# A change to a kernel

A Trainium2 kernel in raw Bass. Each change is traced through the code before it is run; then its result is given, and at the end why.

## The inputs

From the reference program:

~~~python
kernel_name = 'mk_gnn_preln_d4_gnn_r32_7f8534'
~~~

The reference program's inputs, by name, type and shape:

~~~text
x: float32 [3125, 256]
src: int32 [50000]
dst: int32 [50000]
edge_weight: float32 [50000]
L0_gnn_eps: float32 [1]
L0_gnn_W1: float32 [256, 256]
L0_gnn_b1: float32 [256]
L0_gnn_g1: float32 [256]
L0_gnn_be1: float32 [256]
L0_gnn_W2: float32 [256, 256]
L0_gnn_b2: float32 [256]
L0_gnn_g2: float32 [256]
L0_gnn_be2: float32 [256]
L1_gnn_W1: float32 [256, 256]
L1_gnn_b1: float32 [256]
L1_gnn_W2: float32 [512, 256]
L1_gnn_b2: float32 [256]
L1_gnn_Wl: float32 [512, 256]
L1_gnn_bl: float32 [256]
L1_gnn_root_idx: int32 [128]
L2_gnn_W: float32 [256, 256]
L2_gnn_b: float32 [256]
L3_gnn_W1: float32 [256, 1024]
L3_gnn_att_src1: float32 [4, 256]
L3_gnn_att_dst1: float32 [4, 256]
L3_gnn_b1: float32 [1024]
L3_gnn_gn_w: float32 [1024]
L3_gnn_gn_b: float32 [1024]
L3_gnn_gn_ms: float32 [1024]
L3_gnn_W2: float32 [1024, 256]
L3_gnn_att_src2: float32 [1, 256]
L3_gnn_att_dst2: float32 [1, 256]
L3_gnn_b2: float32 [256]
~~~

## The kernel

This version passes the check below. Parts that the changes do not touch are left out, as marked.

~~~python
from contextlib import ExitStack
import concourse.bass as bass
from concourse import mybir
ALU = mybir.AluOpType
ACT = mybir.ActivationFunctionType
F32 = mybir.dt.float32
BF16 = mybir.dt.bfloat16
I32 = mybir.dt.int32
U32 = mybir.dt.uint32
U16 = mybir.dt.uint16
AX_X = mybir.AxisListType.X
N = 3125
Q = 125
NB = N // Q
D = 256
KT = D // 128
E = 50000
EC = E // Q
HEADS = 4
WIDE = HEADS * D
CT = WIDE // 128
ROWS = NB * 128
SC = 8
NSC = EC // SC
EA = 4
ECC = EC // EA
ZQ = 4
ZR = 25
KB = SC // 4
TRASH = ROWS * N
HALF = [(0, 13), (13, 12)]
COLS = [nj * Q for j0, nj in HALF]
CHUNKS = [[(0, 4 * Q), (4 * Q, 4 * Q), (8 * Q, 4 * Q), (12 * Q, Q)], [(0, 4 * Q), (4 * Q, 4 * Q), (8 * Q, 4 * Q)]]
MGROUPS = [[(0, 4), (4, 4), (8, 4), (12, 1)], [(0, 4), (4, 4), (8, 4)]]
PAIRS_OF = [[(b, min(2, nj - b)) for b in range(0, nj, 2)] for j0, nj in HALF]
SIZES = [4, 4, 4, 4, 4, 2, 2, 1]
PG = [(sum(SIZES[:g]), SIZES[g]) for g in range(len(SIZES))]
PARTS = 5
PB = NB // PARTS
PW = PB * Q
LCHUNKS = [(0, 3 * Q), (3 * Q, 2 * Q)]
PUNITS = [(g, part) for g in range(len(SIZES)) for part in range(PARTS)]
LAYERS = 6
TS = 3
CS = 3
STEPS = 2 * HEADS
LCR = 6
HCR = 6
TR = 4
YR = 6
LATER = 2
LN_EPS = 1e-5
BN_EPS = 1e-5
ROUND = 12582912.0
CREDIT = 2
class Chain:
    def __init__(self, eng, sem):
        self.eng, self.sem, self.n, self.iv, self.per = eng, sem, 0, None, 0
    def value(self):
        return self.n if self.iv is None else self.iv * self.per + self.n
    def mark(self, ins):
        self.n += 1
        ins.then_inc(self.sem, 1)
    def join(self, but=0):
        self.eng.wait_ge(self.sem, self.value() - but)
    def __call__(self, ins):
        self.mark(ins)
        self.join()
    def loop(self, trips, per):
        with self.eng.Fori(0, trips) as iv:
            n0 = self.n
            self.iv, self.per = iv, per
            yield iv
            assert self.n - n0 == per, (self.n - n0, per)
        self.iv = None
        self.n = n0 + per * trips
def gnn_stack(nc, x, src, dst, edge_weight, eps0, W01, b01, g01, be01, W02, b02, g02, be02,
              W11, b11, W12, b12, Wl1, bl1, root_idx, W2, b2, W31, as31, ad31, b31, gnw, gnb, gnms,
              W32, as32, ad32, b32, out):
    with ExitStack() as ctx:
        sems = {}
        def S(name):
            if name not in sems:
                sems[name] = ctx.enter_context(nc.semaphore(name))
            return sems[name]
        def sb(name, shape, dt=F32):
            return ctx.enter_context(nc.sbuf_tensor(name, shape, dt))
        pairs = nc.dram_tensor("pairs", (TRASH + SC * 128, 2), F32, kind="Internal").ap()
        wt_d = nc.dram_tensor("wt_d", (NB, 128, N), F32, kind="Internal").ap()
        ct_d = nc.dram_tensor("ct_d", (NB, 128, N), U16, kind="Internal").ap()
        uv_d = [nc.dram_tensor(f"uv{s}_d", (HEADS + 1, 2, COLS[s]), F32, kind="Internal").ap() for s in range(2)]
        wide_d = nc.dram_tensor("wide_d", (128, CT, N), F32, kind="Internal").ap()
        x_d = nc.dram_tensor("x_d", (Q, NB * D), F32, kind="Internal").ap()
        pair_rows = pairs[0:TRASH, :].rearrange("(i p c) t -> i p c t", p=128, c=N)
        X = sb("X", [128, NB, D])
        H = sb("H", [128, NB, D])
        B = sb("B", [128, NB * D])
        Fb = sb("Fb", [128, KT * N])
        R = sb("R", [128, 4 * N])
        PT = sb("PT", [128, 4 * 4 * Q])
        Bn = B[:, :].rearrange("p (j f) -> p j f", f=D)
        F = Fb[:, :].rearrange("p (k n) -> p k n", k=KT)
        G = R[:, 0:2 * N].rearrange("p (k n) -> p k n", k=KT)
        Xf, Hf = [t[:, :, :].rearrange("p j f -> p (j f)") for t in (X, H)]
        LW = COLS[0]
        HW = LW // 2 + 1
        PR = [R[:, s * 8 * PW:(s + 1) * 8 * PW].rearrange("p (m n t) -> p m n t", m=4, t=2) for s in range(2)]
        WSTF = [R[:, 16 * PW:20 * PW], B[:, 2816:2816 + 4 * PW]]
        CSTF = [PT[:, 0:2 * PW], B[:, 0:2 * PW]]
        WST = [t.rearrange("p (b c) -> p b c", b=PB) for t in WSTF]
        CST = [t.bitcast(U16).rearrange("p (b c) -> p b c", b=PB) for t in CSTF]
        aggL = R[:, 0:2 * LW].rearrange("p (k c) -> p k c", k=KT)
        C16 = [R[:, 2 * LW + s * HW:2 * LW + (s + 1) * HW].bitcast(U16) for s in range(CS)]
        TL = [R[:, 2 * N + s * LW:2 * N + (s + 1) * LW] for s in range(TS)]
# ... lines 115 to 118 left out
        LC = [R[:, TR * LW + s * HW:TR * LW + (s + 1) * HW].bitcast(U16) for s in range(LCR)]
        TT = [R[:, s * LW:(s + 1) * LW] for s in range(TR)]
        UV = [[t[:, 0:2 * LW], t[:, 2 * LW:2 * N]] for t in (Hf, B)]
        LCH = [B[:, s * HW:(s + 1) * HW].bitcast(U16) for s in range(HCR)]
# ... lines 123 to 131 left out
        NYC = len(CHUNKS[0]) + len(CHUNKS[1])
# ... lines 133 to 135 left out
        den_of = [denB if k % 2 else (PT[:, 0:LW] if k % 4 else Xf[:, 2 * LW:3 * LW]) for k in range(STEPS)]\
# ... lines 137 to 143 left out
        ident = sb("ident", [128, 128])
        ones = sb("ones", [128, 128])
# ... lines 146 to 167 left out
        dcol = sb("dcol", [128, HALF[0][1]])
# ... lines 169 to 175 left out
        CW = EA * Q
# ... lines 177 to 203 left out
        W = SC * Q
        TRI = R[0:Q, M0:M0 + CW]
        TW = [R[0:Q, M0 + CW + i * (W // 2):M0 + CW + (i + 1) * (W // 2)].bitcast(BF16) for i in range(SC)]
# ... lines 207 to 209 left out
        ps = ctx.enter_context(nc.psum_tensor("ps", [128, 8, 512], F32))
        block = ctx.enter_context(nc.Block())
        NCH = [(n0, min(4 * Q, N - n0)) for n0 in range(0, N, 4 * Q)]
        JP = [(j, min(2, NB - j)) for j in range(0, NB, 2)]
        CB = [(j, min(4, NB - j)) for j in range(0, NB, 4)]
        QG = [(k, j, nj) for j, nj in CB for k in range(KT)]
        WSLOT = [(c % 2) * 4096 if c < len(NCH) - 1 else 8192 for c in range(len(NCH))]
        WSEM = [f"wide_in{c % 2}" if c < len(NCH) - 1 else "wide_in_last" for c in range(len(NCH))]
        NL0, NTR = 4 * len(PUNITS), PB * len(PUNITS)
        def items(k):
            layer, h = divmod(k, 2)
            if layer:
                return [("out", b0, nb) for b0, nb in PAIRS_OF[h]]
            nc_ = len(CHUNKS[h])
            seq = []
            for c in range(nc_ + 1):
                if c < nc_:
                    seq += [("mid", c, co) for co in range(KT)]
                if c:
                    seq += [("bn", b0, nb) for b0, nb in PAIRS_OF[h] if 4 * (c - 1) <= b0 < 4 * c]
            return seq
        AUX = [("w2T", None)] + [("root1", None), ("rootr1", None)]
        PLAN = [[[] for j in range(NB)] for k in range(LAYERS + 1)]
        PLAN[0][NB - 1] = [1]
        PLAN[1][0] = [2]
        for k in range(LAYERS):
            at = 1 if k + 1 < 4 else 2
            for it in items(k):
                AUX.append((it, k))
                PLAN[k + 1][min(at, NB - 1)].append(len(AUX) - 1)
                at += 1
            if k == 1:
                AUX.append(("rootr2", None))
                PLAN[2][at].append(len(AUX) - 1)
        NAUX = len(AUX)
        MID = {}
# ... lines 246 to 248 left out
        FIRST = [min(i for i, (it, kk) in enumerate(AUX) if kk == k) for k in range(LAYERS)]
        LAST = [max(i for i, (it, kk) in enumerate(AUX) if kk == k) for k in range(LAYERS)]
        EVA = [sum(4 if i % 2 == 0 else 3 for i in range(k)) for k in range(LAYERS + 1)]
        EVD = [3 * k for k in range(LAYERS + 1)]
# ... lines 253 to 259 left out
        def bank_of(f, c):
            return (f * 3 + c, 0) if c < 3 else (6, f * Q)
        def ev_acts(k):
            return 4 if k % 2 == 0 else 3
        def results(k):
            half = k % 2
            if k >= STEPS:
                return 1 + len(PAIRS_OF[half])
            return 1 + 3 * len(CHUNKS[half]) + (len(MGROUPS[half]) + 1 if k < STEPS - 2 else 0)
        PRE = [len(MGROUPS[0]) + 1, len(MGROUPS[1]) + 1]
        aux0 = [sum(PRE) + sum(results(i) for i in range(k)) for k in range(STEPS)]
        pre2 = aux0[-1] + results(STEPS - 1)
        aux0 += [pre2 + sum(PRE), pre2 + sum(PRE) + results(STEPS)]
        YN = STEPS // 2 * KT * NYC
        def yn(k, c, co):
            return (k // 2) * KT * NYC + (k % 2) * KT * len(CHUNKS[0]) + c * KT + co
        EVS = [7, 6]
        ev0 = [sum(EVS[i % 2] for i in range(k)) for k in range(STEPS + 3)]
        LNP = [(0, 0, NB), (1, 0, NB)] + [(l,) + HALF[h] for l in (2, 3) for h in range(2)]
        LNAT = 9
        def lnpart(l, half):
            return l if l < 2 else 2 * l - 2 + half
        NCHH = [(HALF[h][0] * Q + o, w) for h in range(2) for o, w in CHUNKS[h]]
        colb = sb("colb", [128, 2 * KT])
        @block.sync
        def _(sp):
            sp.dma_start(dst_i, dst.rearrange("(c k) -> c k", k=CW)).then_inc(S("dst_in"), 16)
            sp.dma_start(src_i, src.rearrange("(c k) -> c k", k=CW)).then_inc(S("src_in"), 16)
            sp.dma_start(wgt_c, edge_weight.rearrange("(c k) -> c k", k=CW)).then_inc(S("wgt_in"), 16)
            sp.dma_start(X[0:Q, :, :], x.rearrange("(j p) f -> p j f", p=Q)).then_inc(S("x_in"), 16)
            sp.wait_ge(S("zero_made"), 1)
            flat = pairs[0:TRASH, :].rearrange("(i p r c) t -> i p r (c t)", p=128, r=ZR, c=N // ZR)
# ... lines 292 to 294 left out
            for i in range(NB + ZQ):
                if i >= ZQ:
                    sp.wait_ge(S(f"zeroed{i % ZQ}"), 16 * (i // ZQ))
                    sp.sem_inc(S("zero_ok"), 1)
                if i < NB:
                    sp.dma_start(flat[i], zero).then_inc(S(f"zeroed{i % ZQ}"), 16)
# ... lines 301 to 319 left out
            def pair_load(i):
                g, part = PUNITS[i]
                j0, nb = PG[g]
                if part == 0:
                    windows = sp.value_load(rneed[0:1, g:g + 1], min_val=1, max_val=NSC)
                    sp.wait_ge(S("rounds_done"), windows)
                    sp.sem_inc(S("pairs_begun"), 1)
                if i >= 2:
                    sp.wait_ge(S("l0_pe"), 4 * (i - 1))
# ... lines 329 to 351 left out
            for q in range(4 * NB, 6 * NB):
                k, j = divmod(q, NB)
                c0, w = HALF[k % 2][0] * Q, COLS[k % 2]
                n = q - 4 * NB
                if n >= CS:
                    sp.wait_ge(S("cast"), n - CS + 1)
                sp.dma_start(C16[n % CS][:, 0:w], ct_d[j, :, c0:c0 + w]).then_inc(S(f"c16_in{n % CS}"), 16)
            def lc_load(r, j, half):
                sp.dma_start(LC[r % LCR][:, 0:COLS[half]], ct_d[j, :, HALF[half][0] * Q:HALF[half][0] * Q + COLS[half]])\
                    .then_inc(S(f"lc_in{r % LCR}"), 16)
            def uv_rows(n, row, half, set_):
                nj = HALF[half][1]
                sp.wait_ge(S("uvr_made"), n + 1)
                sp.dma_start(uv_d[half][row].rearrange("t (j q) -> (t j) q", q=Q), uvr[0:2 * nj, :])\
                    .then_inc(S("uv_out"), 16)
                sp.wait_ge(S("uv_out"), 16 * (n + 1))
                sp.dma_start(UV[set_][half], uv_d[half][row].rearrange("t c -> (t c)").partition_broadcast(128))\
                    .then_inc(S(f"uv_in{half}"), 16)
            def y_store(k, c, co):
                n = yn(k, c, co)
                o, w = CHUNKS[k % 2][c]
                o += HALF[k % 2][0] * Q
                sp.wait_ge(S("y_made"), n + 1)
                sp.dma_start(wide_d[:, (k // 2) * KT + co, o:o + w], yT[:, n % YR, 0:w]).then_inc(S(f"y_out{n % YR}"), 16)
            def result_out(p, i):
                y0 = 1 + len(CHUNKS[p % 2])
                if y0 <= i < y0 + 2 * len(CHUNKS[p % 2]):
                    y_store(p, (i - y0) // KT, (i - y0) % KT)
                if i == results(p) - 1 and p < STEPS - 2:
                    uv_rows(p + 2, p // 2 + 1, p % 2, 0)
            sp.wait_ge(S("l12_pe"), 6 * NB)
# ... lines 383 to 391 left out
            for q in range(STEPS * NB):
                k, j = divmod(q, NB)
                if q < LCR:
                    sp.wait_ge(S("l3_max"), 2 * NB - LCR + q + 1)
# ... lines 396 to 400 left out
                if q == LCR - 1:
                    uv_rows(1, 0, 1, 0)
                if j >= LCR and k >= 1:
                    result_out(k - 1, j - LCR - 2 - LATER)
                if j == NB - 1 and k >= 1:
                    for m in range(1, LCR + 1):
                        result_out(k - 1, NB - 1 + m - LCR - 2 - LATER)
            for i in range(results(STEPS - 1)):
                result_out(STEPS - 1, i)
            for s in range(YR):
                sp.wait_ge(S(f"y_out{s}"), 16 * len(range(s, YN, YR)))
            for c in [0, 1, len(NCH) - 1] + list(range(2, len(NCH) - 1)):
                n0, nn = NCH[c]
                if c == 0:
                    sp.wait_ge(S("l3_pe"), STEPS * NB)
                    sp.wait_ge(S("l3_den"), STEPS * NB)
                    sp.wait_ge(S("l3_t"), STEPS * NB)
                if 2 <= c < len(NCH) - 1:
                    sp.wait_ge(S("ring_pe"), base["z3"] + 4 * (c - 1))
                slot = R[:, WSLOT[c]:WSLOT[c] + CT * nn].rearrange("p (t n) -> p t n", t=CT)
                sp.dma_start(slot, wide_d[:, :, n0:n0 + nn]).then_inc(S(WSEM[c]), 16)
            sp.dma_start(Xf[0:Q, :], x_d[:, :]).then_inc(S("x_back"), 16)
            sp.wait_ge(S("hmax"), 2 * NB)
            sp.wait_ge(S("ring_pe"), base["z3"] + NB)
            for r in range(LCR):
                lc_load(NB * (STEPS + 2) + r, r, 0)
            uv_rows(STEPS, HEADS, 0, 1)
            uv_rows(STEPS + 1, HEADS, 1, 1)
            for q in range(STEPS * NB + LCR, (STEPS + 2) * NB):
                k, j = divmod(q, NB)
                sp.wait_ge(S("l3_t"), q - LCR + 1)
                lc_load(2 * NB + q, j, k % 2)
# ... lines 433 to 438 left out
        def _(pool):
            g = nc.gpsimd
            link = Chain(pool, S("pool_chain"))
            link(g.memset(ident[:, :], 0.0))
            g.affine_select(out=ident[:, :], in_=ident[:, :], compare_op=ALU.not_equal, fill=1.0, base=0,
                            pattern=[[-1, 128]], channel_multiplier=1).then_inc(S("ident_made"), 1)
            link(g.memset(TRI, 1.0))
# ... lines 446 to 448 left out
            g.iota(node[:, :], pattern=[[Q, NB]], base=0, channel_multiplier=1,
                   allow_small_or_imprecise_dtypes=True).then_inc(S("pool_consts"), 1)
            g.iota(tnum[0:1, :], pattern=[[1, NSC]], base=1, channel_multiplier=0,
                   allow_small_or_imprecise_dtypes=True).then_inc(S("pool_consts"), 1)
            g.iota(iota, pattern=[[1, 4 * Q]], base=0, channel_multiplier=0,
                   allow_small_or_imprecise_dtypes=True).then_inc(S("pool_consts"), 1)
            pool.wait_ge(S("zero_tail"), 16)
            pool.wait_ge(S("need_made"), 1)
            for t in range(NSC):
                pool.wait_ge(S("merged"), t + 1)
                if t < NSC // 3:
                    blocks = pool.value_load(bneed[0:1, t:t + 1], min_val=1, max_val=NB)
                    pool.wait_ge(S("zero_ok"), blocks)
                    pool.sem_inc(S("rounds_begun"), 1)
                elif t == NSC // 3:
                    pool.wait_ge(S("zero_ok"), NB)
                if t:
                    pool.wait_ge(S(f"scattered{(t - 1) % 2}"), 16 * SC * ((t + 1) // 2))
                    pool.sem_inc(S("rounds_done"), 1)
                for i in range(SC):
                    c = t * SC + i
                    pool.indirect_dma_start(pairs, bass.IndirectOffsetOnAxis(ap=key_u[:, c:c + 1], axis=0),
                                            val[:, c, :], None, compute_op=ALU.add).then_inc(S(f"scattered{t % 2}"), 16)
            pool.wait_ge(S(f"scattered{(NSC - 1) % 2}"), 16 * SC * (NSC // 2))
            pool.sem_inc(S("rounds_done"), 1)
            def hc_load(r):
                half = r % 2
                pool.dma_start(LCH[r % HCR][:, 0:COLS[half]],
                             ct_d[r // 2, :, HALF[half][0] * Q:HALF[half][0] * Q + COLS[half]])\
                    .then_inc(S(f"hc_in{r % HCR}"), 16)
            pool.wait_ge(S("l3_pe"), STEPS * NB)
# ... lines 480 to 484 left out
        def _(pe):
            mm = nc.tensor.matmul
            def ring_wait(name, n):
                if n >= 4 or (n == 0 and base[name]):
                    pe.wait_ge(S("ring_ev"), base[name] + max(n - 3, 0))
            def features_group(n, node_major, k, j, nj):
                for m in range(nj):
                    last = tr(ps[:, n % 4, m * Q:(m + 1) * Q], node_major[0:Q, j + m, k * 128:(k + 1) * 128],
                              ident[0:Q, 0:Q])
                last.then_inc(S("ring_pe"), 1)
            def feature_product(name, w, inp, ready=None):
                n = 0
                for m, (n0, nn) in enumerate(NCH):
                    if ready:
                        pe.wait_ge(S(ready), KT * (m + 1))
                    for c in range(KT):
                        ring_wait(name, n)
                        for k in range(KT):
                            last = mm(ps[:, n % 4, 0:nn], w[:, k, c * 128:(c + 1) * 128], inp[:, k, n0:n0 + nn],
                                      start=k == 0, stop=k == KT - 1)
                        last.then_inc(S("ring_pe"), 1)
                        n += 1
            def to_nodes(name, feat, ready):
                for n, (j, nj) in enumerate(JP):
                    pe.wait_ge(S(ready), KT * ((j + nj - 1) // 4 + 1))
                    ring_wait(name, n)
                    for m in range(nj):
                        for k in range(KT):
                            last = tr(ps[0:Q, n % 4, m * D + k * 128:m * D + (k + 1) * 128],
                                      feat[:, k, (j + m) * Q:(j + m + 1) * Q], ident[:, :])
                    last.then_inc(S("ring_pe"), 1)
# ... lines 516 to 518 left out
            tr(ps[0:1, 7, 0:ECC], bmax[0:ECC, 0:1], ident[0:ECC, 0:ECC])
            tr(ps[0:1, 7, ECC:2 * ECC], bmin[0:ECC, 0:1], ident[0:ECC, 0:ECC]).then_inc(S("needT"), 1)
            pe.wait_ge(S("key_made"), 1)
            pe.wait_ge(S("wgt_in"), 16)
# ... lines 523 to 529 left out
            def key_rows(t):
                if t >= 2:
                    pe.wait_ge(S("same_made"), SC * (t - 1))
                for c in range(SC):
                    k = key[:, t * SC + c:t * SC + c + 1]
                    last = tr(ps[0:Q, (t % 2) * 2 + c // 4, c % 4 * Q:(c % 4 + 1) * Q], k.to_broadcast([Q, Q]),
                              ident[0:Q, 0:Q])
                last.then_inc(S("rows_made"), 1)
            def sums(t):
                if t >= 2:
                    pe.wait_ge(S("merged"), t - 1)
                for c0 in range(SC):
                    pe.wait_ge(S("same_made"), SC * t + c0 + 1)
                    for c in range(c0, SC):
                        last = mm(ps[0:Q, 4 + t % 2, c * 4:(c + 1) * 4], TW[c0][:, c * Q:(c + 1) * Q],
                                  vals[:, t * SC + c0, :], start=c0 == 0 and c == 0, stop=c0 == c, skip_group_check=True)
                    last.then_inc(S("same_used"), 1)
# ... lines 547 to 690 left out
            def score_columns(j0, nj):
                for j in range(j0, j0 + nj):
                    for k in range(KT):
                        last = mm(ps[0:Q, 6, j * 2 * HEADS:(j + 1) * 2 * HEADS], F[:, k, j * Q:(j + 1) * Q],
                                  va[:, k, :], start=k == 0, stop=k == KT - 1)
                return last
            pe.wait_ge(S("aux_dve"), NAUX)
            pe.wait_ge(S("vsq_made"), 1)
            for k in range(KT):
                last = mm(ps[:, 7, 0:HEADS], ones[:, :], vsq[:, k, :], start=k == 0, stop=k == KT - 1)
            for k in range(CT):
                last = mm(ps[:, 7, HEADS:HEADS + 1], ones[:, :], vsb[:, k:k + 1], start=k == 0, stop=k == CT - 1,
                          skip_group_check=True)
            last.then_inc(S("norms_pe"), 1)
            for n, (k, j, nj) in enumerate(QG):
# ... lines 706 to 708 left out
                features_group(n, Bn, k, j, nj)
                if k == KT - 1 and n >= 2 * KT:
                    pe.wait_ge(S("ring_ev"), base["h5"] + n + 1 - 2 * KT)
                    score_columns(*CB[n // KT - 2])
# ... lines 713 to 716 left out
            pe.wait_ge(S("kb_made"), 1)
            def aux_bank(a, two, first):
                n = a - 1 if two and not first else a
                if n > 0:
                    pe.wait_ge(S("aux_free"), n)
                return 6 + a % 2 if two else 7
            def max_columns(half, g, bank):
                b0, nb = MGROUPS[half][g]
                for b in range(nb):
                    last = tr(ps[0:Q, bank, b * Q:(b + 1) * Q],
                                               macc[half][0:Q, (b0 + b) * Q:(b0 + b + 1) * Q], ident[0:Q, 0:Q])
                last.then_inc(S("aux_full"), 1)
            def uv_columns(n, half, bank):
                nj = HALF[half][1]
                pe.wait_ge(S("uv_made"), n + 1)
                tr(ps[0:2 * nj, bank, 0:Q], uvc[0:Q, 0:2 * nj], ident[0:Q, 0:Q])\
                    .then_inc(S("aux_full"), 1)
            def prelude(a0, sem, n0):
                a = a0
                for half in range(2):
                    for g in range(len(MGROUPS[half])):
                        bank = aux_bank(a, True, a == a0)
                        if g == 0:
                            pe.wait_ge(S(sem), NB * (half + 1) if sem == "l3_max" else 2 * NB)
                        max_columns(half, g, bank)
                        a += 1
                    uv_columns(n0 + half, half, aux_bank(a, True, False))
                    a += 1
            def den_columns(p, bank):
                j0, nj = HALF[p % 2]
                pe.wait_ge(S("l3_den"), NB * (p + 1))
                for b in range(nj):
                    last = mm(ps[0:Q, bank, b:b + 1], den_of[p][0:Q, b * Q:(b + 1) * Q], ones[0:Q, 0:1],
                              start=True, stop=True, skip_group_check=True)
                last.then_inc(S("aux_full"), 1)
            def den_row(p, c, bank):
                o, w = CHUNKS[p % 2][c]
                if c == 0:
                    pe.wait_ge(S("den_inverted"), p + 1)
                for b in range(o // Q, (o + w) // Q):
                    last = tr(ps[:, bank, b * Q - o:(b + 1) * Q - o], dcol[0:Q, b:b + 1].to_broadcast([Q, 128]),
                              ident[0:Q, 0:Q])
                last.then_inc(S("aux_full"), 1)
            def project(p, c, co, bank):
                o, w = CHUNKS[p % 2][c]
                if c == 0 and co == 0:
                    pe.wait_ge(S("agg_ev"), ev0[p + 1])
                m = (p // 2) * D + co * 128
                for f in range(KT):
                    last = mm(ps[:, bank, 0:w], w31[:, f, m:m + 128], aggT[0][:, f, o:o + w], start=f == 0, stop=f == KT - 1)
                last.then_inc(S("aux_full"), 1)
            def result(p, i, two=False):
                if not 0 <= i < results(p):
                    return
                y0 = 1 + len(CHUNKS[p % 2])
                m0 = y0 + 2 * len(CHUNKS[p % 2])
# ... lines 773 to 779 left out
                elif i < results(p) - 1:
                    if i == m0:
                        pe.wait_ge(S("l3_max"), 2 * NB + NB * (p + 1))
                    max_columns(p % 2, i - m0, bank)
                else:
                    uv_columns(p + 2, p % 2, bank)
            def unit(q, rows):
                k, j = divmod(q, NB)
                half = k % 2
                pe.wait_ge(S("l3_t"), q + 1)
                for f in range(KT):
                    for c, (o, w) in enumerate(CHUNKS[half]):
                        bank, at = bank_of(f, c)
                        if j == 0 and k not in (0, STEPS) and bank < 6:
                            pe.wait_ge(S("agg_ev"), ev0[k - 1] + bank + 1)
                        if j == 0 and bank == 6 and f == 0:
                            pe.wait_ge(S("aux_free"), sum(PRE) if k == 0 else aux0[k - 1] if k < STEPS else aux0[k])
                        last = mm(ps[:, bank, at:at + w], rows[0:Q, j, f * 128:(f + 1) * 128], TT[q % TR][0:Q, o:o + w],
                                  start=j == 0 and at == 0, stop=j == NB - 1, skip_group_check=c == 3)
                last.then_inc(S("l3_pe"), 1)
            prelude(0, "l3_max", 0)
            for q in range(STEPS * NB):
                unit(q, Bn)
                if q >= NB:
                    result(q // NB - 1, q % NB - 2)
            for i in range(results(STEPS - 1)):
                result(STEPS - 1, i, True)
            pe.wait_ge(S("agg_ev"), ev0[STEPS])
            pe.wait_ge(S("aux_free"), pre2)
            pe.wait_ge(S("v2_made"), 1)
            n = 0
            for c, (n0, nn) in enumerate(NCH):
                pe.wait_ge(S("wide_norm"), CT * (c + 1))
                slot = R[:, WSLOT[c]:WSLOT[c] + CT * nn].rearrange("p (t n) -> p t n", t=CT)
                for b in range(nn // Q):
                    ring_wait("z3", n)
                    for t in range(CT):
                        last = mm(ps[0:Q, n % 4, 0:D + 2], slot[:, t, b * Q:(b + 1) * Q], w32[:, t, :],
                                  start=t == 0, stop=t == CT - 1)
                    last.then_inc(S("ring_pe"), 1)
                    n += 1
            pe.wait_ge(S("ring_ev"), base["z3"] + NB)
            def out_pair(p, n, bank):
                b0, nb = PAIRS_OF[p % 2][n]
                if n == 0:
                    pe.wait_ge(S("agg_ev"), ev0[p + 1])
                for m in range(nb):
                    for f in range(KT):
                        last = tr(ps[0:Q, bank, m * D + f * 128:m * D + (f + 1) * 128],
                                                   aggT[1][:, f, (b0 + m) * Q:(b0 + m + 1) * Q], ident[:, :])
                last.then_inc(S("aux_full"), 1)
            def out_result(p, i, two=False):
                if not 0 <= i < results(p):
                    return
                bank = aux_bank(aux0[p] + i, two, i == 0)
                if i == 0:
                    den_columns(p, bank)
                else:
                    out_pair(p, i - 1, bank)
# ... lines 839 to 843 left out
            for i in range(results(STEPS + 1)):
                out_result(STEPS + 1, i, True)
        @block.scalar
        def _(act):
            a = nc.scalar.activation
            act.wait_ge(S("edgeT"), 1)
            a(wgt.rearrange("p (c i) -> p i c", i=EA), ps[0:Q, 5, 0:EC].rearrange("p (i c) -> p i c", i=EA), ACT.Copy)\
                .then_inc(S("edges_laid"), 1)
            def normalise(l, half, dst):
                p = lnpart(l, half)
                act.wait_ge(S("ln_var"), p + 1)
                j0, nj = LNP[p][1:]
                a(lns[0:Q, 4, j0:j0 + nj], lns[0:Q, 3, j0:j0 + nj], ACT.Sqrt).then_inc(S("ln_std"), 1)
                act.wait_ge(S("ln_aff"), p + 1)
                for j in range(j0, j0 + nj):
                    a(dst[0:Q, j, :], X[0:Q, j, :], ACT.Relu,
                      scale=lns[0:Q, 4, j:j + 1], bias=lns[0:Q, 5, j:j + 1]).then_inc(S("ln_done"), 1)
            normalise(0, 0, H)
            act.wait_ge(S("stage_clear"), 1)
            def plane_store(i):
                g, part = PUNITS[i]
                j0, nb = PG[g]
                s = i % 2
                act.wait_ge(S("tr_ev"), PB * (i + 1))
                bb = part * PB
                act.dma_start(wt_d[bb:bb + PB, :, j0 * Q:(j0 + nb) * Q].rearrange("b p c -> p b c"),
                              WST[s][:, :, 0:nb * Q]).then_inc(S(f"w_st{s}"), 16)
                with nc.allow_non_contiguous_dma(reason="columns of a block"):
                    act.dma_start(ct_d[bb:bb + PB, :, j0 * Q:(j0 + nb) * Q].rearrange("b p c -> p b c"),
                                  CST[s][:, :, 0:nb * Q]).then_inc(S(f"c_st{s}"), 16)
            for i, (g, part) in enumerate(PUNITS):
# ... lines 875 to 879 left out
                for b in range(PB):
                    n = PB * i + b
                    act.wait_ge(S("tr_pe"), n + 1)
                    a(WST[s][0:Q, b, 0:nb * Q], ps[0:Q, 4 + 2 * (n % 2), 0:nb * Q], ACT.Copy)
                    a(CST[s][0:Q, b, 0:nb * Q], ps[0:Q, 5 + 2 * (n % 2), 0:nb * Q], ACT.Copy).then_inc(S("tr_ev"), 1)
                    if b == 0 and i:
                        plane_store(i - 1)
# ... lines 887 to 909 left out
            def evac_f0(k):
# ... lines 911 to 913 left out
                for c, (o, w) in enumerate(CHUNKS[k % 2]):
                    if c < 3:
# ... lines 916 to 918 left out
                        else:
                            a(dst, src_, ACT.Copy).then_inc(S("evA"), 1)
                    elif k // 2 == 1:
                        for f in range(KT):
                            last = a(aggL[:, f, o:o + w], ps[:, 6, f * Q:(f + 1) * Q], ACT.Identity, bias=colb[:, f:f + 1])
                        last.then_inc(S("evA"), 1)
                    else:
                        a(aggL[:, :, o:o + w], ps[:, 6, 0:KT * Q].rearrange("p (k q) -> p k q", k=KT), ACT.Copy)\
                            .then_inc(S("evA"), 1)
            for k in range(1, 4):
# ... lines 929 to 931 left out
            for q in range(4 * NB, 6 * NB):
                n = q - 4 * NB
                k, j = divmod(q, NB)
                w = COLS[k % 2]
                act.wait_ge(S(f"c16_in{n % CS}"), 16 * (n // CS + 1))
                act.wait_ge(S("l12_pe"), q - TS + 1)
                if n >= TS:
                    act.wait_ge(S("cn_made"), n - TS + 1)
                a(TL[q % TS][0:Q, 0:w], C16[n % CS][0:Q, 0:w], ACT.Copy).then_inc(S("cast"), 1)
                if j == 2:
                    evac_f0(k - 1)
# ... lines 943 to 950 left out
            def exp_unit(q):
                k, j = divmod(q, NB)
                w = COLS[k % 2]
                act.wait_ge(S("l3_a"), q + 1)
                t = TT[q % TR][0:Q, 0:w]
                s2 = asc[0:Q, 2, (k // 2) * NB + j:(k // 2) * NB + j + 1] if k < STEPS else asb[0:Q, 2, j:j + 1]
                a(t, t, ACT.Exp, bias=s2).then_inc(S("l3_exp"), 1)
            def evac_step(k, dst):
                act.wait_ge(S("l3_pe"), (k + 1) * NB)
                if 1 <= k < STEPS:
                    act.wait_ge(S("aux_full"), aux0[k - 1] + 1 + 3 * len(CHUNKS[(k - 1) % 2]))
                if k == STEPS + 1:
                    act.wait_ge(S("aux_full"), aux0[k])
                for f in range(KT):
                    for c, (o, w) in enumerate(CHUNKS[k % 2][0:3]):
                        a(dst[:, f, o:o + w], ps[:, bank_of(f, c)[0], 0:w], ACT.Copy).then_inc(S("agg_ev"), 1)
                if k % 2 == 0:
                    a(dst[:, :, 12 * Q:13 * Q], ps[:, 6, 0:KT * Q].rearrange("p (k q) -> p k q", k=KT), ACT.Copy)\
                        .then_inc(S("agg_ev"), 1)
            for q in range(STEPS * NB):
                exp_unit(q)
                if q >= NB and q % NB == 2:
                    evac_step(q // NB - 1, aggT[0])
            evac_step(STEPS - 1, aggT[0])
            act.wait_ge(S("gn_var"), 1)
            a(aff[:, 1, :], aff[:, 0, :], ACT.Sqrt).then_inc(S("gn_std"), 1)
            act.wait_ge(S("gn_aff"), 1)
            def wide_normalise(c, n0, nn):
                act.wait_ge(S(WSEM[c]), 16 * (c // 2 + 1) if c < len(NCH) - 1 else 16)
                slot = R[:, WSLOT[c]:WSLOT[c] + CT * nn].rearrange("p (t n) -> p t n", t=CT)
                for t in range(CT):
                    a(slot[:, t, :], slot[:, t, :], ACT.Relu, scale=aff[:, 2, t:t + 1], bias=aff[:, 3, t:t + 1])\
                        .then_inc(S("wide_norm"), 1)
            def wide_evac(n):
                act.wait_ge(S("ring_pe"), base["z3"] + n + 1)
                a(H[0:Q, n, :], ps[0:Q, n % 4, 0:D], ACT.Copy)
                a(asb[0:Q, 0, n:n + 1], ps[0:Q, n % 4, D:D + 1], ACT.Identity, scale=kb[0:Q, 0, HEADS:HEADS + 1],
                  bias=small[0:Q, 1:2])
                a(ald[0:Q, n, 0:2], ps[0:Q, n % 4, D:D + 2], ACT.Copy).then_inc(S("ring_ev"), 1)
            for c, (n0, nn) in enumerate(NCH):
                wide_normalise(c, n0, nn)
# ... lines 992 to 1001 left out
        def _(dve):
# ... lines 1003 to 1009 left out
            for t in WSTF + CSTF[1:]:
                link.mark(v_.memset(t[96:128, :], 0.0))
            v_.memset(PT[96:128, :], 0.0).then_inc(S("stage_clear"), 1)
            v_.memset(ones[:, :], 1.0).then_inc(S("ones_made"), 1)
            def block_of(out_, in_i, tmp):
                link(cp(out_, in_i))
                link(ts(tmp, out_, 1.0 / Q, 0.5 / Q - 0.5, ALU.mult, ALU.add))
                link(ts(tmp, tmp, ROUND, None, ALU.add))
                link(ts(tmp, tmp, ROUND, None, ALU.subtract))
# ... lines 1019 to 1078 left out
            def stats_of(j):
                v_.bn_stats(st[0:Q, j, :], X[0:Q, j, :]).then_inc(S("ln_st"), 1)
            def ln_scale(l, half, fold=False):
                p = lnpart(l, half)
                j0, nj = LNP[p][1:]
                L = [lns[0:Q, k, j0:j0 + nj] for k in range(6)]
# ... lines 1085 to 1099 left out
            for t in range(NSC):
# ... lines 1101 to 1117 left out
                if t == 5 + NB:
# ... lines 1119 to 1124 left out
                    link.join()
                    ts(epsI[0:Q, :], ident[0:Q, 0:Q], small[0:Q, 5:6], None, ALU.mult).then_inc(S("eps_made"), 1)
            merged(NSC - 1)
            dve.wait_ge(S("merged"), NSC)
            seen = 0
            for i, (g, part) in enumerate(PUNITS):
# ... lines 1131 to 1133 left out
                for m in range(nb):
                    b = j0 + m - part * PB
                    if 0 <= b < PB:
                        dg = rows[0:Q, m, b * Q:(b + 1) * Q, 1]
                        tt(dg, dg, ident[0:Q, 0:Q], ALU.add).then_inc(S("diag"), 1)
                        seen += 1
                for c, (o, w) in enumerate(LCHUNKS):
# ... lines 1141 to 1190 left out
            def root_row(src_, leaky):
                if leaky:
                    link(ts(small[:, 26:28], src_, 0.01, None, ALU.mult))
                    link(tt(rootc[:, :], small[:, 26:28], src_, ALU.max))
                else:
                    link(cp(rootc[:, :], src_))
                for k in range(KT):
                    link.mark(ts(rootb[:, k, :], ones[:, 0:Q], rootc[:, k:k + 1], None, ALU.mult))
                link.join()
                dve.sem_inc(S("rootb"), 1)
# ... lines 1201 to 1276 left out
            def count_tile(q):
# ... lines 1278 to 1283 left out
                if j0 <= j < j0 + nj:
                    dg = t[:, (j - j0) * Q:(j - j0 + 1) * Q]
                    tt(dg, dg, ident[0:Q, 0:Q], ALU.subtract).then_inc(S("minus"), 1)
                    dve.wait_ge(S("minus"), j + 1)
                c = cn[h][0:Q, 0:w]
# ... lines 1289 to 1338 left out
            link(tt(vsb, ab[:, 0, :], ab[:, 2, :], ALU.mult))
            dve.sem_inc(S("vsq_made"), 1)
            ln_scale(3, 1)
            dve.wait_ge(S("norms_pe"), 1)
# ... lines 1343 to 1347 left out
            link.mark(ts(kb[:, 3, :], kb[:, 1, :], -2.0 + 4e-6, None, ALU.mult))
            link(v_.reciprocal(kb[:, 0, :], kb[:, 2, :]))
            dve.sem_inc(S("kb_made"), 1)
            for n, (k, j, nj) in enumerate(QG):
                dve.wait_ge(S("ring_pe"), base["h5"] + n + 1)
# ... lines 1353 to 1360 left out
            dve.wait_ge(S("ald_made"), 1)
            def max_unit(t, dst, score, first, done, name):
                if first:
                    ts(dst, t, score, None, ALU.min).then_inc(S(name), 1)
                else:
                    dve.wait_ge(S(name), done)
                    stt(dst, t, score, dst, ALU.min, ALU.max).then_inc(S(name), 1)
            def max_out(a, half, g, adc, hd, bank):
# ... lines 1369 to 1371 left out
                v_.tensor_reduce(out=mcol[0:Q, 0, b0:b0 + nb], in_=ps[0:Q, bank, 0:nb * Q].rearrange("p (b q) -> p b q", q=Q),
                                 axis=AX_X, op=ALU.max).then_inc(S("aux_free"), 1)
                if b0 + nb < nj:
                    return
                dve.wait_ge(S("aux_free"), a + 1)
                m0, m1 = mcol[0:Q, 0, 0:nj], mcol[0:Q, 1, 0:nj]
                link(ts(m0, m0, kb[0:Q, 2, hd:hd + 1], kb[0:Q, 3, hd:hd + 1], ALU.mult, ALU.add))
# ... lines 1379 to 1381 left out
                link(stt(uvc[0:Q, nj:2 * nj], adc, 0.2, m1, ALU.mult, ALU.subtract))
                dve.sem_inc(S("uv_made"), 1)
            def uv_out(a, n, half, bank):
                nj = HALF[half][1]
                dve.wait_ge(S("aux_full"), a + 1)
                if n:
                    dve.wait_ge(S("uv_out"), 16 * n)
                cp(uvr[0:2 * nj, :], ps[0:2 * nj, bank, 0:Q]).then_inc(S("aux_free"), 1)
                dve.wait_ge(S("aux_free"), a + 1)
                dve.sem_inc(S("uvr_made"), 1)
            def ad_of(h, half):
                j0, nj = HALF[half]
                return ald[0:Q, j0:j0 + nj, h]
            def prelude_half(a, n, half, adc, hd):
                for g in range(len(MGROUPS[half])):
                    max_out(a + g, half, g, adc, hd, 6 + (a + g) % 2)
                g = len(MGROUPS[half])
                uv_out(a + g, n, half, 6 + (a + g) % 2)
            def den_inverse(a, p, bank):
                nj = HALF[p % 2][1]
                dve.wait_ge(S("aux_full"), a + 1)
                v_.reciprocal(dcol[0:Q, 0:nj], ps[0:Q, bank, 0:nj]).then_inc(S("aux_free"), 1)
                dve.wait_ge(S("aux_free"), a + 1)
                dve.sem_inc(S("den_inverted"), 1)
            def den_row_out(a, o, w, bank):
                dve.wait_ge(S("aux_full"), a + 1)
                cp(rden[:, o:o + w], ps[:, bank, 0:w]).then_inc(S("aux_free"), 1)
            def y_out(a, k, c, co, bank):
                n = yn(k, c, co)
                o, w = CHUNKS[k % 2][c]
                dve.wait_ge(S("aux_full"), a + 1)
                dve.wait_ge(S("aux_free"), a)
                if n >= YR:
                    dve.wait_ge(S(f"y_out{n % YR}"), 16 * (n // YR))
                    dve.wait_ge(S("gst_made"), n - YR + 1)
                tt(yT[:, n % YR, 0:w], ps[:, bank, 0:w], rden[:, o:o + w], ALU.mult).then_inc(S("aux_free"), 1)
                dve.wait_ge(S("aux_free"), a + 1)
                dve.sem_inc(S("y_made"), 1)
                v_.bn_stats(gst[:, (k // 2) * KT + co, (k % 2) * len(CHUNKS[0]) + c, :], yT[:, n % YR, 0:w])\
                    .then_inc(S("gst_made"), 1)
            def result_in(p, i, two=False):
                if not 0 <= i < results(p):
                    return
                a = aux0[p] + i
                y0 = 1 + len(CHUNKS[p % 2])
                m0 = y0 + 2 * len(CHUNKS[p % 2])
                bank = 6 + a % 2 if two else 7
                if i == 0:
                    den_inverse(a, p, bank)
                elif i < y0:
                    o, w = CHUNKS[p % 2][i - 1]
                    den_row_out(a, o, w, bank)
                elif i < m0:
                    y_out(a, p, (i - y0) // KT, (i - y0) % KT, bank)
                elif i < results(p) - 1:
                    max_out(a, p % 2, i - m0, ad_of(p // 2 + 1, p % 2), p // 2 + 1, bank)
                else:
                    uv_out(a, p + 2, p % 2, bank)
            def den_add(q):
                k, j = divmod(q, NB)
                w = COLS[k % 2]
                dve.wait_ge(S("l3_t"), q + 1)
                d, t = den_of[k][0:Q, 0:w], TT[q % TR][0:Q, 0:w]
                if j:
                    dve.wait_ge(S("l3_den"), q)
                    tt(d, d, t, ALU.add).then_inc(S("l3_den"), 1)
                else:
                    if q == 0:
                        dve.wait_ge(S("x_out"), 16)
                    p = k - 2 if k % 2 else k - 4
                    if p >= 0:
                        dve.wait_ge(S("aux_full"), aux0[p] + len(CHUNKS[p % 2]))
                    cp(d, t).then_inc(S("l3_den"), 1)
            def score(q):
                k, j = divmod(q, NB)
                half, w = k % 2, COLS[k % 2]
                u = UV[k // STEPS][half]
                s8 = asc[0:Q, 1, (k // 2) * NB + j:(k // 2) * NB + j + 1] if k < STEPS else asb[0:Q, 1, j:j + 1]
                if q >= TR:
                    dve.wait_ge(S("l3_pe"), q - TR + 1)
                    dve.wait_ge(S("l3_den"), q - TR + 1)
                if j == 0:
                    dve.wait_ge(S(f"uv_in{half}"), 16 * (k // 2 + 1))
                stt(TT[q % TR][0:Q, 0:w], u[0:Q, 0:w], s8, u[0:Q, w:2 * w], ALU.add, ALU.max).then_inc(S("l3_a"), 1)
            def weights(q):
                k, j = divmod(q, NB)
                half, w = k % 2, COLS[k % 2]
                r = 2 * NB + q
                t, lc = TT[q % TR][0:Q, 0:w], LC[r % LCR][0:Q, 0:w]
                dve.wait_ge(S(f"lc_in{r % LCR}"), 16 * (r // LCR + 1))
                if k < STEPS - 2:
                    max_unit(lc, macc[half][0:Q, :], asc[0:Q, 0, (k // 2 + 1) * NB + j:(k // 2 + 1) * NB + j + 1],
                             j == 0, r, "l3_max")
                dve.wait_ge(S("l3_exp"), q + 1)
                stt(t, t, 1.0, lc, ALU.min, ALU.mult).then_inc(S("l3_t"), 1)
            def attention(q0, q1, beside):
                score(q0)
                score(q0 + 1)
                for q in range(q0, q1):
                    if q + 2 < q1:
                        score(q + 2)
                    if q > q0:
                        den_add(q - 1)
                    weights(q)
                    beside(q)
                den_add(q1 - 1)
            for r in range(2 * NB):
                half, j = divmod(r, NB)
                dve.wait_ge(S(f"lc_in{r % LCR}"), 16 * (r // LCR + 1))
                max_unit(LC[r % LCR][0:Q, 0:COLS[half]], macc[half][0:Q, :], asc[0:Q, 0, j:j + 1], j == 0, r, "l3_max")
                if r == NB + 3:
                    prelude_half(0, 0, 0, ad_of(0, 0), 0)
            prelude_half(PRE[0], 1, 1, ad_of(0, 1), 0)
            def results_in(q):
                k, j = divmod(q, NB)
                if k:
                    result_in(k - 1, j - 2 - LATER)
            attention(0, STEPS * NB, results_in)
            for i in range(results(STEPS - 1)):
                result_in(STEPS - 1, i, True)
            dve.wait_ge(S("gst_made"), YN)
            for t in range(CT):
# ... lines 1504 to 1513 left out
            dve.wait_ge(S("gn_std"), 1)
            link(v_.reciprocal(aff[:, 1, :], aff[:, 1, :]))
            link(tt(aff[:, 2, :], aff[:, 1, :], colw[:, 1, :], ALU.mult))
            link(tt(aff[:, 4, :], aff[:, 4, :], aff[:, 2, :], ALU.mult))
            tt(aff[:, 3, :], colw[:, 2, :], aff[:, 4, :], ALU.subtract).then_inc(S("gn_aff"), 1)
            for r in range(2 * NB):
                n, half = divmod(r, 2)
                if half == 0:
                    dve.wait_ge(S("ring_ev"), base["z3"] + n + 1)
                dve.wait_ge(S(f"hc_in{r % HCR}"), 16 * (r // HCR + 1))
                max_unit(LCH[r % HCR][0:Q, 0:COLS[half]], macc[half][0:Q, :], asb[0:Q, 0, n:n + 1], n == 0, r - 1, "hmax")
            dve.wait_ge(S("hmax"), 2 * NB)
            link.mark(ts(asb[0:Q, 1, :], ald[0:Q, :, 0], 0.8, None, ALU.mult))
# ... lines 1527 to 1529 left out
            def out_in(p, i, two=False):
# ... lines 1531 to 1536 left out
                if i == 0:
                    v_.reciprocal(dcol[0:Q, 0:nj], ps[0:Q, bank, 0:nj]).then_inc(S("aux_free"), 1)
                    dve.wait_ge(S("aux_free"), a + 1)
                    return
                b0, nb = PAIRS_OF[p % 2][i - 1]
# ... lines 1542 to 1547 left out
                dve.sem_inc(S("aux_free"), 1)
            def outs_in(q):
                k, j = divmod(q, NB)
                if k == STEPS and j == 8:
                    dve.wait_ge(S("x_back"), 16)
                    link(tt(X[0:Q, :, :], X[0:Q, :, :], bcs[0:Q, 4, :].unsqueeze(1).to_broadcast([Q, NB, D]), ALU.add))
                if k == STEPS + 1:
                    out_in(STEPS, j - 2 - LATER)
# ... lines 1556 to 1558 left out
_INS = ["x", "src", "dst", "edge_weight", "L0_gnn_eps", "L0_gnn_W1", "L0_gnn_b1", "L0_gnn_g1", "L0_gnn_be1",
# ... lines 1560 to 1563 left out
def kernel(**inputs):
# ... lines 1565 to 1570 left out
    for name in _INS:
        a = _np.ascontiguousarray(inputs[name])
        arrays["in_" + name] = a
        args.append(nc.dram_tensor("in_" + name, a.shape, _mybir.dt.from_np(a.dtype), kind="ExternalInput").ap())
    args.append(nc.dram_tensor("out_0", (N, D), F32, kind="ExternalOutput").ap())
# ... lines 1576 to 1579 left out
~~~

## The check

Each version is built for the chip and then run in the instruction-level simulator with its race detector on. The run must end, and the outputs must be finite and agree with the reference within bounds. A version can fail by a data race, a semaphore race, a deadlock, NaN or inf, wrong values, a read of memory that it has not written, or a refusal by the build. The simulator fills memory that was never written with NaN and refuses most reads of bytes that still belong to an earlier tile. The race detector takes semaphore waits and drains, with what follows from them, as order. Queue order serves between TensorE's matmuls and transposes, except in the row-tile case below; on another engine it does not order a compute instruction's write after an earlier compute instruction's read, whatever the distance. It also counts as data races, when nothing orders them, two engines on one PSUM bank and 32-partition quadrant, reads included; two matmuls from different row tiles of one tiling mode into one bank and quadrant; and two Pool instructions in which different Q7 cores both read or both write the same 16 partitions, the cores being counted from each operand's start partition. A wait on an engine's compute instruction covers its earlier compute instructions. Most reads of SBUF or PSUM bytes last written under another tensor's name are refused, padding included.

## Change 1, to the kernel above

~~~diff
--- before.py
+++ after.py
@@ -273,6 +273,15 @@
         YN = STEPS // 2 * KT * NYC
         def yn(k, c, co):
             return (k // 2) * KT * NYC + (k % 2) * KT * len(CHUNKS[0]) + c * KT + co
+        DPE = STEPS - 2
+        DQ = [(2, 0, 2 * Q), (3, 1, 0)]
+        DW = [(8 * Q, COLS[0]), (0, 0)]
+        denQ = PT[:, LW:LW + 3 * Q]
+        def den_span(k):
+            return DW[k % 2] if k < DPE else (0, COLS[k % 2])
+        def den_adds(q):
+            k, j = divmod(q, NB)
+            return sum(NB for i in range(k) if den_span(i)[1]) + (j if k < STEPS + 2 and den_span(k)[1] else 0)
         EVS = [7, 6]
         ev0 = [sum(EVS[i % 2] for i in range(k)) for k in range(STEPS + 3)]
         LNP = [(0, 0, NB), (1, 0, NB)] + [(l,) + HALF[h] for l in (2, 3) for h in range(2)]
@@ -413,7 +422,7 @@
                 n0, nn = NCH[c]
                 if c == 0:
                     sp.wait_ge(S("l3_pe"), STEPS * NB)
-                    sp.wait_ge(S("l3_den"), STEPS * NB)
+                    sp.wait_ge(S("l3_den"), den_adds(STEPS * NB))
                     sp.wait_ge(S("l3_t"), STEPS * NB)
                 if 2 <= c < len(NCH) - 1:
                     sp.wait_ge(S("ring_pe"), base["z3"] + 4 * (c - 1))
@@ -744,10 +753,16 @@
                     a += 1
             def den_columns(p, bank):
                 j0, nj = HALF[p % 2]
-                pe.wait_ge(S("l3_den"), NB * (p + 1))
-                for b in range(nj):
+                d0, d1 = den_span(p)
+                if d1:
+                    pe.wait_ge(S("l3_den"), den_adds(NB * (p + 1)))
+                for b in range(d0 // Q, d1 // Q):
                     last = mm(ps[0:Q, bank, b:b + 1], den_of[p][0:Q, b * Q:(b + 1) * Q], ones[0:Q, 0:1],
                               start=True, stop=True, skip_group_check=True)
+                if p < DPE:
+                    pe.wait_ge(S("den_out"), p + 1)
+                    for i in range(DQ[p % 2][0]):
+                        last = tr(ps[0:Q, bank, (i + 1) * 128:(i + 2) * 128], denQ[:, i * Q:(i + 1) * Q], ident[:, :])
                 last.then_inc(S("aux_full"), 1)
             def den_row(p, c, bank):
                 o, w = CHUNKS[p % 2][c]
@@ -792,10 +807,20 @@
                         bank, at = bank_of(f, c)
                         if j == 0 and k not in (0, STEPS) and bank < 6:
                             pe.wait_ge(S("agg_ev"), ev0[k - 1] + bank + 1)
+                        if j == 0 and bank == 6 and f == 0 and 0 < k <= DPE:
+                            pe.wait_ge(S("den_out"), k)
                         if j == 0 and bank == 6 and f == 0:
                             pe.wait_ge(S("aux_free"), sum(PRE) if k == 0 else aux0[k - 1] if k < STEPS else aux0[k])
                         last = mm(ps[:, bank, at:at + w], rows[0:Q, j, f * 128:(f + 1) * 128], TT[q % TR][0:Q, o:o + w],
                                   start=j == 0 and at == 0, stop=j == NB - 1, skip_group_check=c == 3)
+                if k < DPE:
+                    if j == 0 and k:
+                        pe.wait_ge(S("den_out"), k)
+                    nb, first, at = DQ[half]
+                    for c in range(4):
+                        last = mm(ps[c * 32:(c + 1) * 32, 6, at:at + nb * Q], ones[0:Q, 0:32],
+                                  TT[q % TR][0:Q, c * nb * Q:(c + 1) * nb * Q],
+                                  start=j == 0 and first == 1, stop=j == NB - 1, skip_group_check=True)
                 last.then_inc(S("l3_pe"), 1)
             prelude(0, "l3_max", 0)
             for q in range(STEPS * NB):
@@ -967,6 +992,9 @@
                 if k % 2 == 0:
                     a(dst[:, :, 12 * Q:13 * Q], ps[:, 6, 0:KT * Q].rearrange("p (k q) -> p k q", k=KT), ACT.Copy)\
                         .then_inc(S("agg_ev"), 1)
+                if k < DPE:
+                    nb, first, at = DQ[k % 2]
+                    a(denQ[:, 0:nb * Q], ps[:, 6, at:at + nb * Q], ACT.Copy).then_inc(S("den_out"), 1)
             for q in range(STEPS * NB):
                 exp_unit(q)
                 if q >= NB and q % NB == 2:
@@ -1399,8 +1427,17 @@
                 uv_out(a + g, n, half, 6 + (a + g) % 2)
             def den_inverse(a, p, bank):
                 nj = HALF[p % 2][1]
+                d0, d1 = den_span(p)
                 dve.wait_ge(S("aux_full"), a + 1)
-                v_.reciprocal(dcol[0:Q, 0:nj], ps[0:Q, bank, 0:nj]).then_inc(S("aux_free"), 1)
+                if p < DPE:
+                    nb = DQ[p % 2][0]
+                    if d1:
+                        link.mark(v_.reciprocal(dcol[0:Q, d0 // Q:d1 // Q], ps[0:Q, bank, d0 // Q:d1 // Q]))
+                    link(v_.reciprocal(dcol[0:Q, 0:4 * nb].rearrange("p (c i) -> p i c", i=nb),
+                                       ps[0:Q, bank, 128:128 * (nb + 1)].rearrange("p (i c r) -> p i c r", i=nb, c=4)[:, :, :, 0]))
+                    dve.sem_inc(S("aux_free"), 1)
+                else:
+                    v_.reciprocal(dcol[0:Q, 0:nj], ps[0:Q, bank, 0:nj]).then_inc(S("aux_free"), 1)
                 dve.wait_ge(S("aux_free"), a + 1)
                 dve.sem_inc(S("den_inverted"), 1)
             def den_row_out(a, o, w, bank):
@@ -1439,11 +1476,14 @@
                     uv_out(a, p + 2, p % 2, bank)
             def den_add(q):
                 k, j = divmod(q, NB)
-                w = COLS[k % 2]
+                d0, d1 = den_span(k)
+                if not d1:
+                    return
+                n = den_adds(q)
                 dve.wait_ge(S("l3_t"), q + 1)
-                d, t = den_of[k][0:Q, 0:w], TT[q % TR][0:Q, 0:w]
+                d, t = den_of[k][0:Q, d0:d1], TT[q % TR][0:Q, d0:d1]
                 if j:
-                    dve.wait_ge(S("l3_den"), q)
+                    dve.wait_ge(S("l3_den"), n)
                     tt(d, d, t, ALU.add).then_inc(S("l3_den"), 1)
                 else:
                     if q == 0:
@@ -1459,7 +1499,8 @@
                 s8 = asc[0:Q, 1, (k // 2) * NB + j:(k // 2) * NB + j + 1] if k < STEPS else asb[0:Q, 1, j:j + 1]
                 if q >= TR:
                     dve.wait_ge(S("l3_pe"), q - TR + 1)
-                    dve.wait_ge(S("l3_den"), q - TR + 1)
+                    if den_adds(q - TR + 1):
+                        dve.wait_ge(S("l3_den"), den_adds(q - TR + 1))
                 if j == 0:
                     dve.wait_ge(S(f"uv_in{half}"), 16 * (k // 2 + 1))
                 stt(TT[q % TR][0:Q, 0:w], u[0:Q, 0:w], s8, u[0:Q, w:2 * w], ALU.add, ALU.max).then_inc(S("l3_a"), 1)
~~~

### Trace

**Step 1, the hunks in order.**
1. New names: `DPE`=6, `DQ`=[(2,0,250),(3,1,0)], `DW`=[(1000,1625),(0,0)], `denQ`=PT columns 1625..2000, `den_span`, `den_adds`.
2. SP: the `l3_den` threshold before the wide loads.
3. `den_columns`: fewer column products, a wait on the new `den_out`, transposes of `denQ` into the aux bank.
4. `unit`: `den_out` waits, four products into `ps[c*32:(c+1)*32, 6, ...]`; `l3_pe` moves to the last of them.
5. `evac_step`: bank 6 copied to `denQ`, increments `den_out`.
6. `den_inverse`: two reciprocals into `dcol`, then `sem_inc` of `aux_free`.
7. `den_add` narrowed or skipped; count from `den_adds`.
8. `score`: `l3_den` threshold.

**Step 2, counts of `l3_den`.** Adds happen in steps 0, 2, 4, 6, 7, 8 and 9, 25 each, 175 in all. `den_adds(25)`=25, `den_adds(50)`=25, `den_adds(51)`=26, `den_adds(200)`=75+50=125, `den_adds(225)`=150, `den_adds(250)`=175. SP waits for 125, which step 7's last add supplies. `den_columns(8)` and `(9)` wait for 150 and 175, both reachable. In `den_add(51)` the wait is 26, which is exactly the adds before it. No printed wait still names the old total. Other waits on this semaphore in omitted lines cannot be judged.

**Step 3, is a TT slot overwritten too early in odd steps?** `score(q)` reuses the slot of unit q-4. At q=30 the slot held unit 26 (step 1), which has no vector add. Its readers are ACT's in-place Exp in `exp_unit`, then the in-place `weights`, which waits for `l3_exp`, and PE. `pe.wait_ge(S("l3_t"), q + 1)` precedes the PE reads, and `dve.wait_ge(S("l3_pe"), q - TR + 1)` asks for 27, which is unit 26 finished. Since `l3_pe` hangs on the last denominator product, and the Trainium skill's TensorE page says matmuls complete in program order, the wait covers the new reads too. At q=56 unit 52 is an add: `den_adds(53)`=28 covers units 50, 51 and 52. At q=4 the threshold is 1. The slot is safe.

**Step 4, the bank 6 layout.** Step 0 (half 0): features occupy 0..125 and 125..250; denominators 250..500, below 512. Step 1 (half 1) has three chunks, all in banks 0..5, so bank 6 holds only denominators at 0..375. TT reads: 4·250=1000 columns and 4·375=1500 columns, both inside the half's width. The moving size is 250 or 375, the stationary operand is `ones[0:Q, 0:32]`, and the outputs start at 0, 32, 64, 96. All use one row position and different column positions, so the row-tile hazard does not arise.

**Step 5, does an open group lose its written bits?** At half 0, j=0, the f=0, c=3 product starts with `at == 0` and clears bank 6 on all four quadrants. The f=1 product and the four denominator products follow with start False: their bits are clear, so they overwrite. If any denominator product had start True, features would lose their bits, but `first`=0 prevents it. At half 1 each of the four products starts with True at j=0; the PSUM page of the Trainium skill limits the clearing to the quadrant written, so each clears only its own. For j=1..24 everything adds. The sums are right.

**Step 6, do ACT reads of bank 6 meet PE writes?** `evac_step(k)` waits for `l3_pe` (k+1)·25, then reads agg columns for even k, then the denominators, giving `den_out`=k+1. PE in unit 25 writes banks 0..5 and then waits `den_out` 1 before its first bank 6 write. In unit 50, the new wait with `bank == 6 and f == 0` asks for 2. In unit 150 (k=6) it asks for 6, supplied by k=5. Step 7's units leave bank 6 alone; step 8's first writes follow `agg_ev` ev0[8]. Before step 0 the prelude uses of bank 6 are closed by `aux_free` sum(PRE). Results 0..5 go to bank 7, since `aux_bank` with two False returns 7.

**Step 7, can the new waits close a cycle?** Unit 25 needs `evac_step(0)`, which ACT reaches after `exp_unit(27)`. That needs `score(27)`, requiring `l3_pe` 24 and `den_adds(24)`=24, both from step 0. The evacuation itself waits for `l3_pe` 25. For k=1 it also needs `aux_full` aux0[0]+13, whose items PE issues by j=14 of step 1. Nothing reaches back to the blocked unit.

**Step 8, `denQ`.** Bytes: 1625+375=2000, exactly PT's width. All 128 partitions are written by ACT from four filled quadrants, so a 128-row transpose reads no unwritten row. PE waits `den_out` p+1 before it. The rewrite in `evac_step(k)` waits for `aux_full` past item 0 of step k-1, hence past the transposes. `den_of` in PT uses 0..1625, disjoint. The printed layer 0 use `CSTF[0]` ends at 1250, and the PT memset rows are ordered by `stage_clear`, which ACT waits. Whether an omitted alias uses the 375-column tail during attention is left out; no printed line shows one.

**Step 9, the aux bank and index map.** Half 0: products at columns 8..12, transposes at 128..384. Half 1: transposes at 128..512, ending at the bank edge. Output of transpose i is [125, 128]; column c·32 holds block c·nb+i. The read `[:, :, :, 0]` has shape [125, nb, 4], and the destination `"p (c i) -> p i c"` addresses block c·nb+i. Both match. Blocks 0..7 plus 8..12 fill 13 in half 0, and 12 in half 1. Transposing over the bank clears bits at most, not the finished columns. With an empty range in half 1, `last` comes from the transpose, so it is defined. The exact definition of `tr` is omitted; its fp32 use elsewhere is of this form.

**Step 10, `aux_free` by `sem_inc`.** Could it overtake an earlier attached increment? The item before each `den_inverse` with p<6 is an `uv_out`, which ends after `dve.wait_ge(S("aux_free"), a + 1)`. The two reciprocals are marked and joined by `link` before the increment. PE's release and the later `den_inverted` both follow finished writes. PE's earlier reads of `dcol` finished before the `aux_full` values DVE already consumed.

**Step 11, reuse of the vector accumulators.** k=4 starts over k=0's buffer after `aux_full` aux0[0]+4, past item 0. k=6 follows k=2 alike. k=7 starts `denB` fresh with `cp`, so the unused odd steps leave no missing first write. A copy at j=0 needs no `l3_den` wait of its own here: it does not read the accumulator, and where the buffer held earlier sums, DVE's `aux_full` waits order it after those adds, since `den_columns` waited for `l3_den`.

**Step 12, weighing.** No fault follows from printed lines. The riskiest new access is the denominator accumulation in bank 6 beside ACT's evacuation. It is closed by `pe.wait_ge(S("den_out"), k)` and by `start=j == 0 and first == 1`. The remaining doubt is the PT tail and omitted aliases. The forecast is that the version passes.

Verdict before the run: it passes the check (chance of passing: 80 in 100).

### Result

The version passed the check. It also gave the right result on a Trainium2 chip.

## Why change 1 passed

A near version failed with a data race:

~~~text
PsumBankConflict: PSUM bank conflict (core 0): PE WRITE(ps) and the earlier Activation READ(ps) both use PSUM bank 6, partitions 0-31, and nothing orders them: the earlier instruction is Activation instruction #787 and engine PE is only synchronized with Activation instructions through #783.
Prior Instruction I-15296 : ACT Activation out=[dt.float32@PT_set+1625:[[2000, 128], [1, 375]]] in=[dt.float32@ps_set+3072:[[4096, 128], [1, 375]], 0, 1, 0] func=ActivationFunctionType.Copy  update:S[den_out]++1
[cut]
~~~

From that version to this one:

~~~diff
--- before.py
+++ after.py
@@ -808,4 +808,6 @@
                         if j == 0 and k not in (0, STEPS) and bank < 6:
                             pe.wait_ge(S("agg_ev"), ev0[k - 1] + bank + 1)
+                        if j == 0 and bank == 6 and f == 0 and 0 < k <= DPE:
+                            pe.wait_ge(S("den_out"), k)
                         if j == 0 and bank == 6 and f == 0:
                             pe.wait_ge(S("aux_free"), sum(PRE) if k == 0 else aux0[k - 1] if k < STEPS else aux0[k])
~~~

The weak point is bank 6 at an even step. `unit` writes features there (f=0, chunk 3) early in trip j=0, while ACT's last read of the bank is the new copy into `denQ` at the end of `evac_step(k-1)`.

After an odd step ACT issues six `agg_ev` copies (banks 0 to 5), then the 375-column copy. Before bank 6, PE has waited only for `ev0[k - 1] + bank + 1` on banks 0, 1 and 2, so for three copies. The message fits: PE is synchronised through #783, the third copy, and the read is #787, four later. It names `update:S[den_out]++1` and the [1, 375] read, so the reader is an odd step's copy. PE's write is likely the f=0 feature product.

In the near version `pe.wait_ge(S("den_out"), k)` stood only before the denominator products, after the features, and not at all for k=6. `aux_free` at aux0[k-1] counts the results up to step k-2 and needs nothing of `evac_step(k-1)`. The added wait under `0 < k <= DPE` closes steps 2, 4 and 6. In odd steps no feature product touches bank 6, and the later wait suffices.

The rule, two engines on one bank and quadrant need an order, is in the message and on the Trainium skill's PSUM page.

The trace in hindsight. The forecast was right. Step 6 decided it: it set the bank 6 feature write of unit 50 against ACT's copy, with `den_out` 2 from step 1, and gave unit 150 its 6. Step 12 named the same wait. Recounted: 175 adds in all, 125 at SP, 28 for unit 52, 13 aux items by j=14, and 2000 columns of PT. The pass settles two doubts: the tail of PT left open in step 8, and waits on `l3_den` in omitted lines (step 2). Step 9 rested on the unprinted definition of `tr`, and step 11 on `den_of`, partly left out; the run bears both out.

To carry over. When a change adds one more read of a PSUM bank at the end of an evacuation, find the other engine's first write to that bank in the next step and check that a wait before it counts the new read; a wait before a later write in the same unit is too late.
